# A change to a kernel

A Trainium2 kernel in raw Bass. Each change is traced through the code before it is run; then its result is given, and at the end why.

## The inputs

From the reference program:

~~~python
kernel_name = 'mk_decoder_postln_d1_seqx_r8_cc8c5e'
~~~

The reference program's inputs, by name, type and shape:

~~~text
x: float32 [32, 64, 256]
ctx_2048: float32 [32, 64, 256]
L0_attn_w_project: float32 [768, 256]
L0_attn_w_out: float32 [256, 256]
L0_xattn_Wq: float32 [64, 64]
L0_xattn_bq: float32 [64]
L0_xattn_Wk: float32 [64, 64]
L0_xattn_bk: float32 [64]
L0_xattn_Wv: float32 [64, 64]
L0_xattn_bv: float32 [64]
L0_xattn_Wo: float32 [64, 64]
L0_xattn_bo: float32 [64]
L0_ffn_w1: float32 [1024, 256]
L0_ffn_b1: float32 [1024]
L0_ffn_ln_g: float32 [1024]
L0_ffn_ln_b: float32 [1024]
L0_ffn_w2: float32 [256, 1024]
L0_ffn_b2: float32 [256]
~~~

## The kernel

This version passes the check below. Parts that the changes do not touch are left out, as marked.

~~~python
import itertools
from contextlib import ExitStack
import numpy as np
import concourse.bass as bass
from concourse import mybir
ALU = mybir.AluOpType
ACT = mybir.ActivationFunctionType
AXL = mybir.AxisListType
F32 = mybir.dt.float32
BF16 = mybir.dt.bfloat16
F16 = mybir.dt.float16
P = 128
D = 256
NPAIR = 16
SEQ = 64
SH, SD = 16, 16
XH, XC = 8, 8
INNER = 1024
# ... lines 19 to 46 left out
def build_layer(nc, x, xT, ctx, wpT, woT, xW, xB, rows, w1T, w2T, attn_tables, rotary_tables, out):
    with ExitStack() as outer:
        es = outer
        def sb(name, shape, dt=F32):
            return es.enter_context(nc.sbuf_tensor(name, shape, dt))
        def bank(name, dt=F32):
            return es.enter_context(nc.psum_tensor(name, [P, 2048 // (4 if dt == F32 else 2)], dt))
        def sem(name):
            return es.enter_context(nc.semaphore(name))
# ... lines 56 to 60 left out
        ident, mask = att_tab[:, 0:P], att_tab[:, P:P + SEQ]
# ... lines 62 to 75 left out
        gam, bet, b1r = (row_tab[:, D + INNER * k:D + INNER * (k + 1)] for k in range(3))
# ... lines 77 to 106 left out
        EARLY = 4
        HLO = sb("HLO", [P, EARLY, INNER])
# ... lines 109 to 112 left out
        f_ps, f_sb, xb2 = event("f_ps"), sem("f_sb"), event("xb2")
# ... lines 114 to 172 left out
        W_SUM, W_TOTAL, W_ROUND = 2, 6, 7
# ... lines 174 to 191 left out
        def u_transpose(pe, i, ps):
            wait(pe, u_sb, i, 1)
            for u in range(2):
                for b in range(2):
                    q = 2 * u + b
                    last = nc.tensor.transpose(ps[:, P * q:P * q + P], US[:, b, P * u:P * u + P], ident)
            last.then_inc(ut_ps.sem, 1)
        def att_transpose(pe, i, ps):
            wait(pe, u_nrm, i, 2)
            for u in range(2):
                last = nc.tensor.transpose(ps[:, P * u:P * u + P], AN[:, u].rearrange("p b c -> p (b c)"), ident)
# ... lines 203 to 282 left out
        def f_done(v):
            return 2 * (v + 1) if v < EARLY else EARLY + v + 1
# ... lines 285 to 315 left out
        def _(sp):
# ... lines 317 to 402 left out
            def body(i):
# ... lines 404 to 425 left out
                if W_TOTAL <= i.v < W_TOTAL + 4:
                    load_rows(i.v - W_TOTAL)
# ... lines 428 to 432 left out
        def _(pe):
# ... lines 434 to 468 left out
            def transpose_p(a):
                wait(pe, s_norm, a, 1)
                for g in range(2):
                    ps = use(g_b[2 - g], pt_sb, a, g + 1)
                    for j in range(4):
                        h = 2 * (4 * g + j)
                        last = nc.tensor.transpose(ps[:, P * j:P * j + P],
                                                   SP[:, h:h + 2, :].rearrange("p h s -> p (h s)"), ident)
# ... lines 477 to 531 left out
            def max_transpose(i, b, g):
                ps = use(g_b[g], mt_sb, i, 2 * b + 2)
                wait(pe, mx_red, i, 8 * b + 8)
                nc.tensor.matmul(ps[0:16, 0:P], MX[:, b].rearrange("p e h u -> p (e h u)"), ident,
# ... lines 536 to 560 left out
                                            VA[:, i.p, sc, b].rearrange("p h c -> p (h c)")[:, own:own + 32],
                                            PB[:, (2 * m + j % 2) % 4, j // 2, :],
                                            start=s4 == 0 and sc == 0, stop=s4 == 1 and sc == 1)
                last.then_inc(pv.sem, 1)
            def pv_step(v, m):
                late = int(v >= NPAIR - 2)
                return 16 * v + 2 * m + 2 + late
            def weight_total(g):
                use(g_b[g], Event(s_wq, 0), Pair(0, 0), 1)
                pe.wait_ge(s_wabs, 8)
                pe.wait_ge(s_late, NLATE)
                nc.tensor.matmul(g_b[g][:, 0:8], ones[:], wsum[:].rearrange("p k c -> p (k c)"), start=True, stop=True).then_inc(s_wtot, 1)
            def early_product(v):
                pe.wait_ge(s_tsb, batch_of(v) + 1)
                if v == 0:
                    wait(pe, mx_red, Pair(0, NPAIR - 1), 16)
                for c in range(2):
                    if v > 0:
                        pe.wait_ge(f_sb, f_done(v - 1) - 1 + c)
                    m = first_half(pe, v, c, mx_b[c][:, :])
                m.then_inc(f_ps.sem, 1)
            def idle_products(n):
                for _ in range(n):
                    nc.tensor.matmul(u_b[:, :], identb[:], maskb[:].rearrange("p h s -> p (h s)"), start=True, stop=True)
            pe.wait_ge(ld_wp, 16)
            def body(i):
                prev, nxt, j, a = i.plus(-1), i.plus(1), i.plus(2), i.plus(3)
                for s in range(16):
                    ahead, n = tile_at(i, s + AHEAD)
                    if real(ahead):
                        max_ready(ahead, n)
                        max_head(ahead, n, 0)
                    if real(i):
                        exp_ready(i, s)
                        exp_head(i, s, 0)
                    if real(ahead):
                        max_head(ahead, n, 1)
                    if real(i):
                        exp_head(i, s, 1)
                    if real(prev) and pv_step(prev.v, 7) == 16 * i.v + s:
                        pv_quad(prev, 7)
                    if s == 1 and fresh(a):
                        qk_proj(a, g_b[2])
                    if s == 2 and real(i):
                        max_transpose(i, 1, 0)
                    if s == (2 if i.v >= 0 else 5) and real(j):
                        rotary_proj("q", g_b[1], j)
                    if s == 3 and real(prev):
                        u_transpose(pe, prev, use(g_b[2], u_nrm, prev, 2))
                    if s == 4 and fresh(a):
                        scores(a)
                    if s == 5 and real(prev):
                        att_transpose(pe, prev, use(g_b[2], at_sb, prev, 1))
                    if s == 7 and real(nxt):
                        xv_proj(nxt)
                    if s == 9 and fresh(a):
                        rotary_proj("k", g_b[2], a)
                    if s == 9 and real(prev):
                        x_out_proj(pe, prev, use(g_b[1], ln2, prev, 1))
                    if s == 10 and real(nxt):
                        max_transpose(nxt, 0, 0)
                    if s == 12 and real(i.plus(4)):
                        v_proj(i.plus(4), g_b[0])
                    if s == (12 if i.v >= 0 else 8) and real(a):
# ... lines 625 to 631 stand in the diff
                    if i.v < 0:
                        idle_products({2: 1, 3: 1, 4: 1, 6: 2, 10: 1, 13: 1, 14: 1, 15: 1}.get(s, 0))
                    for n, (turn, step) in enumerate(T_STEPS):
                        if i.v == turn and s == step:
                            pe.wait_ge(s_tab, 4)
                            numbers_transpose(pe, n, use(g_b[2], Event(s_tsb, 0), Pair(0, 0), n + 1)[:, :].bitcast(F16))
                    if i.v == NPAIR - 1 and s in F_STEPS:
                        early_product(F_STEPS.index(s))
                    for m in range(7):
                        if real(i) and pv_step(i.v, m) == 16 * i.v + s:
                            pv_quad(i, m)
            def prologue():
                p0, p1, p2 = (Pair(0, n) for n in range(3))
                qk_proj(p0, g_b[2])
                pe.wait_ge(ld_wv, 16)
                v_proj(p0, mx_b[0])
                rotary_proj("k", e_b[0], p0)
                pe.wait_ge(s_tab, 3)
                scores(p0)
                qk_proj(p1, g_b[2])
                pe.wait_ge(s_init, NINIT)
                idle_products(12)
                transpose_p(p0)
                idle_products(2)
                self_pv(p0)
                idle_products(2)
                out_proj(p0)
                idle_products(2)
                scores(p1)
                v_proj(p1, mx_b[0])
                rotary_proj("q", mx_b[1], p0)
                rotary_proj("k", e_b[1], p1)
                qk_proj(p2, g_b[2])
                idle_products(5)
                transpose_p(p1)
                idle_products(2)
                self_pv(p1)
                idle_products(2)
                out_proj(p1)
                idle_products(2)
# ... lines 672 to 677 stand in the diff
        @block.scalar
        def _(act):
            def qk_copy(a, bank):
                wait(act, qk_ps, a, 1)
                if has(a, 1):
                    wait(act, sc_ps, a.plus(-1), 1)
                    for c in range(2):
                        wait(act, km[c], a.plus(-1), 1)
                nc.scalar.activation(QK[:].rearrange("p c t -> p (c t)"), bank[:, :], ACT.Copy).then_inc(qk_sb.sem, 1)
            def v_copy(a, bank):
                wait(act, vs_ps, a, 1)
                if has(a, 1):
                    act.wait_ge(crossed, 32 * a.v)
                    wait(act, ao_ps, a.plus(-1), 1)
                nc.scalar.activation(VS[:], bank[:, 0:D], ACT.Copy).then_inc(vs_sb.sem, 1)
                for b in range(2):
                    rows = slice(SEQ * b, SEQ * b + SEQ)
                    nc.scalar.activation(VM[rows, b].rearrange("p (j e f) -> p j e f", e=2, f=SD)[:, :, b],
                                         bank[rows, 0:D].rearrange("p (j e f) -> p j e f", e=2, f=SD)[:, :, b],
                                         ACT.Copy).then_inc(vs_sb.sem, 1)
            def self_exp(a, r):
                wait(act, sc_sub, a, 4 - r)
                part_r = SP[:].rearrange("p (c r k) s -> p c r (k s)", c=2, r=2)[:, :, r]
                nc.scalar.activation(part_r, part_r, ACT.Exp, scale=SD ** -0.5).then_inc(s_exp.sem, 1)
            def pt_copy(a):
                for g in range(2):
                    wait(act, pt_ps, a, g + 1)
                    if has(a, 1):
                        wait(act, ao_ps, a.plus(-1), 1)
                    nc.scalar.activation(PT[:, 4 * g:4 * g + 4, :].rearrange("p j t -> p (j t)"),
                                         g_b[2 - g][:, :], ACT.Copy).then_inc(pt_sb.sem, 1)
            def ao_copy(a):
                wait(act, ao_ps, a, 1)
                if has(a, 1):
                    wait(act, op_ps, a.plus(-1), 1)
                nc.scalar.activation(AO[:].rearrange("p c t -> p (c t)"), g_b[2][:, 0:D], ACT.Copy).then_inc(ao_sb.sem, 1)
            def mt_copy(i, b, g):
                wait(act, mt_ps, i, b + 1)
                before = i.plus(b - 1)
                if b == 1 or has(i, 1):
                    act.wait_ge(mrow[before.ring][1 - b], NMROW * (before.rounds + 1))
                nc.scalar.activation(MR[0:16, :], g_b[g][0:16, 0:P], ACT.Copy, scale=-1.0).then_inc(mt_sb.sem, 1)
            def exp_tile(i, n):
                wait(act, e_ps, i, n + 1)
                if has(i, 1) or n >= 4:
                    act.wait_ge(pv.sem, 8 * i.v + n // 2 - 1)
                nc.scalar.activation(PB[:, n % 4].rearrange("p e t -> p (e t)"), e_b[n % 2][:, :], ACT.Exp,
                                     scale=XC ** -0.5).then_inc(e_sb.sem, 1)
            def u_copy(i):
                wait(act, pv, i, 8)
                if has(i, 1):
                    wait(act, ut_ps, i.plus(-1), 1)
                nc.scalar.activation(US[:].rearrange("p s t -> p (s t)"), u_b[:, :], ACT.Copy).then_inc(u_sb.sem, 1)
            def norm1(a):
                wait(act, ln1, a, 6)
                nc.scalar.activation(XALL[:, a.v, :], Y1[:], ACT.Identity, bias=rs1[:, 2:3], scale=rs1[:, 1:2]).then_inc(ln1.sem, 1)
            def xv_copy(v):
                wait(act, xv_ps, v, 1)
                if has(v, 2):
                    wait(act, pv, v.plus(-2), 8)
                act.wait_ge(s_ones, 2)
                nc.scalar.activation(VA[:, v.p].rearrange("p s b h c -> p (s b) h c")[:, :, :, 0:XC],
                                     g_b[1][:, 0:D].rearrange("p (q h c) -> p q h c", q=4, h=XH),
                                     ACT.Copy).then_inc(xv_sb.sem, 1)
# ... lines 742 to 850 left out
        def _(dve):
# ... lines 852 to 898 left out
            def mt_low(i, b, g):
                wait(dve, mt_sb, i, 2 * b + 1)
                nc.vector.scalar_tensor_tensor(out=MR[32:48, :], in0=g_b[g][0:16, 0:P], scalar=-1.0, in1=MR[0:16, :],
                                               op0=ALU.mult, op1=ALU.subtract).then_inc(mt_sb.sem, 1)
            def weight_clip(n, step):
                w, q, k, c = WEIGHTS[n]
                cols = slice(512 * c, 512 * c + 512)
                if step == 0:
                    dve.wait_ge(s_wround, n + 1)
                    nc.vector.tensor_scalar(w[:, cols], w[:, cols], ROUND, 1.0, ALU.subtract, ALU.min).then_inc(s_wclip, 1)
                else:
                    dve.wait_ge(s_wclip, 4 * (n // 2) + n % 2 + 1)
                    nc.vector.tensor_scalar(q[:].rearrange("p k n -> p (k n)")[:, cols], w[:, cols],
                                            -1.0, None, ALU.max).then_inc(s_wclip, 1)
            def early_bias(v):
                wait(dve, f_ps, Pair(0, v), 1)
                dve.wait_ge(ld_rows, 16 * 4)
                for c in range(2):
                    cols = slice(512 * c, 512 * c + 512)
                    nc.vector.scalar_tensor_tensor(out=HLO[:, v, cols], in0=mx_b[c][:, :], scalar=deq1[:, v:v + 1],
                                                   in1=b1r[:, cols], op0=ALU.mult, op1=ALU.add).then_inc(f_sb, 1)
            def weight_scale():
                dve.wait_ge(s_wtot, 1)
                nc.vector.tensor_reduce(wtot[:], g_b[2][:, 0:8].rearrange("p (k c) -> p k c", k=2), AXL.X, ALU.add).then_inc(s_wq, 1)
                dve.wait_ge(s_wq, 1)
                nc.vector.tensor_scalar(wmean[:], wtot[:], 1.0 / (D * INNER), 1e-5, ALU.mult, ALU.max).then_inc(s_wq, 1)
                dve.wait_ge(s_wq, 2)
                nc.vector.reciprocal(winv[:], wmean[:]).then_inc(s_wq, 1)
            ones_rows(nc.vector, 1)
            dve.wait_ge(ld_att, 16)
            for r in range(2):
                own = slice(HALF * r, HALF * r + HALF)
                nc.vector.tensor_copy(identb[own, :].rearrange("p (b t) -> p b t", b=2),
                                      ident[own, own].unsqueeze(1).broadcast_to([HALF, 2, HALF])).then_inc(s_tab, 1)
            nc.vector.tensor_copy(maskb[:], mask.unsqueeze(1).broadcast_to([P, 8, SEQ])).then_inc(s_tab, 1)
            def body(i):
                prev, nxt, j, a = i.plus(-1), i.plus(1), i.plus(2), i.plus(3)
                for s in range(16):
                    ahead, n = tile_at(i, s + AHEAD)
                    if real(ahead):
                        max_tile(ahead, n)
                    if s == 2 and real(i):
                        mt_low(i, 1, 0)
                    if s == (2 if i.v >= 0 else 5) and real(j):
                        rotate("q", g_b[1], j)
                    if s == 3 and real(prev):
                        u_norm(dve, prev, 2)
                    if s == 4 and fresh(a):
                        row_max(a, 1)
                        row_max(a, 0)
                        minus_max(a, 1)
                    if s == 7 and fresh(a):
                        minus_max(a, 0)
                    if s == (9 if i.v >= 0 else 4) and real(a):
                        self_sum(a)
                    if s == 9 and real(a) and not fresh(a):
                        rotate("k", e_b[1], a)
                    if s == 10 and real(nxt):
                        mt_low(nxt, 0, 0)
                    if s == 10 and fresh(a):
                        rotate("k", g_b[2], a)
                    if s == 10 and real(prev):
                        norm2_stats(dve, prev, 1)
                    if s == 14 and real(prev):
# ... lines 963 to 969 stand in the diff
                    if s in (5, 6, 7, 8) and i.v in (NPAIR - 3, NPAIR - 1):
                        factor(dve, i.v // (NPAIR - 1), s - 5)
                    if i.v == NPAIR - 1 and s - 1 in F_STEPS:
                        early_bias(F_STEPS.index(s - 1))
                    if s == 1 and W_ROUND <= i.v - 1 < W_ROUND + 4:
                        for step in range(2):
                            for piece in range(2):
                                weight_clip(2 * (i.v - 1 - W_ROUND) + piece, step)
            def prologue():
                p0, p1, p2 = (Pair(0, n) for n in range(3))
                k_mask(dve, nc.vector, p0, 0, km)
                row_max(p0, 1)
                row_max(p0, 0)
                minus_max(p0, 1)
                minus_max(p0, 0)
                rotate("k", e_b[0], p0)
                self_sum(p0)
                self_norm(dve, nc.vector, p0)
                nc.vector.tensor_copy(identh[:], ident).then_inc(s_tab, 1)
                norm1_stats(p0)
                row_max(p1, 1)
                row_max(p1, 0)
                minus_max(p1, 1)
                minus_max(p1, 0)
                rotate("q", mx_b[1], p0)
                self_sum(p1)
                self_norm(dve, nc.vector, p1)
                rotate("k", e_b[1], p1)
                norm1_stats(p1)
                row_max(p2, 1)
                row_max(p2, 0)
                minus_max(p2, 1)
                minus_max(p2, 0)
            prologue()
            bodies(dve, body)
        @block.gpsimd
        def _(pool):
            for t, v in ((epsc, EPS), (half, -0.5)):
                nc.gpsimd.memset(t[:], v).then_inc(s_init, 1)
            nc.gpsimd.memset(VM[:], 0.0).then_inc(s_init, 1)
            for half_cols, v in ((0, 1.0), (1, 0.0)):
                nc.gpsimd.memset(VA[:].rearrange("p a s b h (z c) -> p (a s b h) z c", z=2)[:, :, half_cols], v).then_inc(s_ones, 1)
            for t, v in ((ones, 1.0), (halves, -0.5), (rnd, ROUND), (rnd16, ROUND16), (nrnd16, -OFF16)):
                nc.gpsimd.memset(t[:], v).then_inc(s_late, 1)
            pool.wait_ge(s_ones, 2)
            pool.wait_ge(s_late, NLATE)
            pool.wait_ge(s_init, NINIT)
            ones_rows(nc.gpsimd, 0)
            pool.wait_ge(s_pad[0], 2)
            pool.wait_ge(ld_att, 16)
            def prologue():
                p0, p1, p2 = (Pair(0, n) for n in range(3))
                k_mask(pool, nc.gpsimd, p0, 1, km)
                split_parts(pool, nc.gpsimd, "k", p0)
                for c in range(2):
                    k_mask(pool, nc.gpsimd, p1, c, km)
                rstd(pool, ln1, p0, mv1, rs1)
                split_parts(pool, nc.gpsimd, "q", p0)
                for c in range(2):
                    k_mask(pool, nc.gpsimd, p2, c, km)
                split_parts(pool, nc.gpsimd, "k", p1)
            def row_parts(steps):
                mid, low, own = slice(32, 64), slice(64, 96), slice(0, 96)
                for k in steps:
# ... lines 1034 to 1094 left out
        HHI = sb("HHI", [P, NPAIR - EARLY, INNER])
# ... lines 1096 to 1107 left out
        zs, zg, n_ps, ymax, sqr = event("zs"), event("zg"), event("n_ps"), event("ymax"), event("sqr")
        mom, DG = sb("mom", [P, 2, 6]), sb("DG", [P, 2, P])
        eps3, s_eps, s_rz = sb("eps3", [P, 3]), sem("s_eps"), sem("s_rz")
        s_base, s_root, fac = sem("s_base"), sem("s_root"), event("fac", 4)
        qd, q2_ps, q2_sb, z_ps = event("qd"), event("q2_ps"), event("q2_sb"), event("z_ps")
        zn, zshift, on = event("zn", 3), event("zshift"), event("on")
        st_o = [sem(f"st_o{p}") for p in range(2)]
        b1_banks = outer.enter_context(ExitStack())
        es = b1_banks
        t_b = [bank(f"t_b{n}", F16) for n in range(2)]
        f_b = [es.enter_context(nc.psum_tensor(f"f_b{n}", [P, INNER], F32)) for n in range(2)]
        b1_banks.close()
        es = outer
        tail_banks.close()
        n_b = [es.enter_context(nc.psum_tensor(f"n_b{n}", [P, INNER], F32)) for n in range(3)]
        r_b, z_b = bank("r_b", F16), bank("z_b")
        block = es.enter_context(nc.Block())
        last = Pair(0, NPAIR - 1)
        TURNS2 = NPAIR + 8
        def row_h(i):
            return HLO[:, i.v, :] if i.v < EARLY else HHI[:, i.v - EARLY, :]
        def pair_at(t, lag):
            return Pair(0, t - lag) if 0 <= t - lag < NPAIR else None
        LAG_G, LAG_N, LAG_Z = 1, 4, 6
        DRAIN = NPAIR + LAG_G
        LATE, AHEAD_G = NPAIR - 4, 4
        @block.scalar
        def _(act):
            def first_value(v):
                act.wait_ge(f_sb, f_done(v))
                i = Pair(0, v)
                nc.scalar.activation(row_h(i), row_h(i), ACT.Silu).then_inc(silu.sem, 1)
            def second_value(i):
                wait(act, silu, i, 1)
                nc.scalar.activation(row_h(i), row_h(i), ACT.Gelu).then_inc(gelu.sem, 1)
            def second_values(t):
                if i := pair_at(t, 4):
                    wait(act, ymax, i, 1)
                    if has(i, 1):
                        wait(act, sqr, i.plus(-1), 1)
                    nc.scalar.activation(SQ[:], n_b[i.ring][:, :], ACT.Square, scale=INNER ** -0.5,
                                         accum_out=mom[:, t % 2, 3:4]).then_inc(sqr.sem, 1)
                j = pair_at(t, 5)
                if j:
                    wait(act, fac, j, 3)
                    if has(j, 2):
                        wait(act, q2_ps, j.plus(-2), 1)
                    nc.scalar.activation(Q2[:, j.p, :], n_b[j.ring][:, :], ACT.Copy, bias=ROUND16,
                                         scale=sc[:, j.v, 6:7]).then_inc(qd.sem, 1)
                if (i := pair_at(t, 2)) and i.v != NPAIR - 1:
                    wait(act, shift, i, 1)
                    nc.scalar.activation(row_h(i)[:, SPLIT:], row_h(i)[:, SPLIT:], ACT.Identity, bias=nmh[:, i.p, 0:1],
                                         scale=root[:, (i.v + LAG_G) % 4, 0:1]).then_inc(zs.sem, 1)
                if (i := pair_at(t, 0)) and i.v >= AHEAD_G:
                    second_value(i)
                if j:
                    wait(act, q2_ps, j, 1)
                    if has(j, 2):
                        wait(act, z_ps, j.plus(-2), 1)
                    nc.scalar.activation(Q2T[:, j.p].rearrange("p k t -> p (k t)"), r_b[:, :],
                                         ACT.Copy, bias=-OFF16).then_inc(q2_sb.sem, 1)
            for v in range(LATE):
                first_value(v)
                if v == 0:
# ... lines 1172 to 1180 stand in the diff
            for t in range(TURNS2):
                second_values(t)
                if t == 2:
                    first_value(LATE)
                if t == 3:
                    for v in range(LATE + 1, NPAIR):
                        first_value(v)
        @block.gpsimd
        def _(pool):
            def power(t, cols, lags, done):
                if not any(pair_at(t, lag) for lag in lags):
                    pool.sem_inc(s_root, 1)
                    return
                if LAG_G in lags and (i := pair_at(t, LAG_G)):
                    wait(pool, hn, i, 3)
                if LAG_N in lags and (i := pair_at(t, LAG_N)):
                    wait(pool, sqr, i, 1)
                if LAG_Z in lags and (i := pair_at(t, LAG_Z)):
                    wait(pool, zn, i, 3)
                nc.gpsimd.tensor_tensor(base[:, t % 2, cols], mom[:, t % 2, 1::2][:, cols], eps3[:, cols], ALU.add).then_inc(s_eps, 1)
                powers.append(t)
                pool.wait_ge(s_eps, len(powers))
                nc.gpsimd.tensor_tensor(root[:, t % 4, cols], base[:, t % 2, cols], halves[:, cols], ALU.pow).then_inc(done, 1)
            def row_out(z):
                wait(pool, zshift, z, 1)
                if has(z, 2):
                    pool.wait_ge(st_o[z.p], 16 * z.uses)
                nc.gpsimd.tensor_scalar(O[:, z.p, :], Z[:, z.ring, :], root[:, (z.v + LAG_Z) % 4, 2:3], nmz[:, z.p, 0:1],
                                        ALU.mult, ALU.add).then_inc(on.sem, 1)
            def upper_product(i):
                wait(pool, zs, i, 1)
                nc.gpsimd.tensor_tensor(row_h(i)[:, SPLIT:], row_h(i)[:, SPLIT:], gam[:, SPLIT:], ALU.mult).then_inc(zg.sem, 1)
            def turn(t):
                z, i = pair_at(t, LAG_Z + 1), pair_at(t, 2)
                if z and t < DRAIN:
                    row_out(z)
                if i:
                    pool.wait_ge(s_root, t)
                    if has(i, 2):
                        wait(pool, n_ps, i.plus(-2), 1)
                    nc.gpsimd.tensor_scalar(DG[:, i.p, :], ident, root[:, (t - 1) % 4, 0:1], None, ALU.mult).then_inc(s_dg.sem, 1)
                if t >= DRAIN:
                    if pair_at(t, LAG_N):
                        power(t, slice(1, 2), (LAG_N,), s_root)
                    if z:
                        row_out(z)
                    if pair_at(t, LAG_Z):
                        power(t, slice(2, 3), (LAG_Z,), s_rz)
                else:
                    power(t, slice(0, 3), (LAG_G, LAG_N, LAG_Z), s_root)
                if i and i.v != NPAIR - 1:
                    upper_product(i)
            powers = []
            nc.gpsimd.memset(eps3[:], EPS).then_inc(s_base, 1)
            add_row(pool, 12)
            add_row(pool, 13)
            rstd(pool, ln2, last, mv2, rs2)
            wait(pool, ln2, last, 6)
            nc.gpsimd.tensor_scalar(XALL[:, last.v, :], Y2[:], rs2[:, 1:2], rs2[:, 2:3], ALU.mult, ALU.add).then_inc(ln2.sem, 1)
            mean_power(pool, 2)
            quantise(pool, 14)
            quantise(pool, 15)
            add_row(pool, 14)
            add_row(pool, 15)
            for t in range(TURNS2):
                turn(t)
        @block.tensor
        def _(pe):
            def first_product(v):
                i = Pair(0, v)
                pe.wait_ge(s_tsb, batch_of(v) + 1)
                if v - 2 >= EARLY:
                    pe.wait_ge(f_sb, f_done(v - 2))
                for c in range(2):
                    m = first_half(pe, v, c, f_b[i.p][:, 512 * c:512 * c + 512])
                m.then_inc(f_ps.sem, 1)
            def row_sum(i):
                if has(i, 3):
                    wait(pe, qd, i.plus(-3), 1)
                for c in range(2):
                    nc.tensor.matmul(n_b[i.ring][:, 512 * c:512 * c + 512], sel[:], BP[:, 512 * c:512 * c + 512],
                                     start=True, stop=False)
            def row_product(i):
                wait(pe, s_low, i, 1)
                wait(pe, s_dg, i, 1)
                if i.v != NPAIR - 1:
                    wait(pe, zg, i, 1)
                low = INNER if i.v == NPAIR - 1 else SPLIT
                for c in range(2):
                    for stat, cols in ((DG[:, i.p, :], slice(512 * c, min(512 * c + 512, low))),
                                       (ident, slice(max(512 * c, low), 512 * c + 512))):
                        if cols.start < cols.stop:
                            m = nc.tensor.matmul(n_b[i.ring][:, cols], stat, row_h(i)[:, cols], start=False,
                                                 stop=cols.stop == 512 * c + 512)
                m.then_inc(n_ps.sem, 1)
            def numbers(j):
                wait(pe, qd, j, 1)
                if has(j, 1):
                    wait(pe, q2_sb, j.plus(-1), 1)
                for k in range(8):
                    m = nc.tensor.transpose(r_b[:, P * k:P * k + P], low_half(Q2[:, j.p, P * k:P * k + P]), identh[:])
                m.then_inc(q2_ps.sem, 1)
            def second_product(j):
                wait(pe, q2_sb, j, 1)
                if has(j, 1):
                    wait(pe, zn, j.plus(-1), 1)
                for k in range(8):
                    m = nc.tensor.matmul(z_b[:, 0:D], Q2T[:, j.p, k, :], w2q[:, k, :], start=k == 0, stop=k == 7)
                m.then_inc(z_ps.sem, 1)
            u_transpose(pe, last, g_b[1])
            for v in range(EARLY, NPAIR):
                first_product(v)
                if v == EARLY:
                    numbers_transpose(pe, 3, t_b[0])
# ... lines 1295 to 1325 stand in the diff
            def first_bias(v):
                i = Pair(0, v)
                wait(dve, f_ps, i, 1)
                nc.vector.scalar_tensor_tensor(out=row_h(i), in0=f_b[i.p][:], scalar=deq1[:, v:v + 1],
                                               in1=b1r, op0=ALU.mult, op1=ALU.add).then_inc(f_sb, 1)
            def row_ceiling(f, prev):
                nc.vector.tensor_scalar(sc[:, f.v, 4:5], sc[:, f.v, 1:2], prev[:, 1:2], 1e-5,
                                        ALU.mult, ALU.max).then_inc(fac.sem, 1)
            def row_inverse(f):
                wait(dve, fac, f, 1)
                nc.vector.reciprocal(sc[:, f.v, 5:6], sc[:, f.v, 4:5]).then_inc(fac.sem, 1)
            def row_factors(f, prev):
                wait(dve, fac, f, 2)
                nc.vector.tensor_scalar(sc[:, f.v, 6:7], sc[:, f.v, 5:6], prev[:, 1:2], 127.0,
                                        ALU.mult, ALU.mult).then_inc(fac.sem, 1)
                nc.vector.tensor_scalar(sc[:, f.v, 7:8], sc[:, f.v, 4:5], wmean[:, 1:2], 1.0 / 127.0,
                                        ALU.mult, ALU.mult).then_inc(fac.sem, 1)
            def lower_columns(g, t):
                low = INNER if g.v == NPAIR - 1 else SPLIT
                nc.vector.scalar_tensor_tensor(out=row_h(g)[:, 0:low], in0=row_h(g)[:, 0:low], scalar=mom[:, (t - 1) % 2, 0:1],
                                               in1=gam[:, 0:low], op0=ALU.subtract, op1=ALU.mult).then_inc(s_low.sem, 1)
            def shift_h(g, t, prev):
                if has(g, 2):
                    wait(dve, zs, g.plus(-2), 1)
                nc.vector.tensor_scalar(nmh[:, g.p, 0:1], mom[:, (t - 1) % 2, 0:1], prev[:, 0:1], -1.0,
                                        ALU.mult, ALU.mult).then_inc(shift.sem, 1)
            def shift_z(o, t, prev):
                if has(o, 2):
                    wait(dve, on, o.plus(-2), 1)
                nc.vector.tensor_scalar(nmz[:, o.p, 0:1], mom[:, (t - 1) % 2, 4:5], prev[:, 2:3], -1.0,
                                        ALU.mult, ALU.mult).then_inc(zshift.sem, 1)
            def row_max_abs(j):
                wait(dve, n_ps, j, 1)
                nc.vector.tensor_reduce(sc[:, j.v, 1:2], n_b[j.ring][:, :], AXL.X, ALU.max,
                                        apply_absolute_value=True).then_inc(ymax.sem, 1)
            def z_sum(z):
                wait(dve, z_ps, z, 1)
                wait(dve, xb2, z, 1)
                if has(z, 3):
                    wait(dve, on, z.plus(-3), 1)
                nc.vector.scalar_tensor_tensor(out=Z[:, z.ring, :], in0=z_b[:, 0:D], scalar=sc[:, z.v, 7:8],
                                               in1=XALL[:, z.v, :], op0=ALU.mult, op1=ALU.add).then_inc(zn.sem, 1)
            def z_stats(z):
                wait(dve, zn, z, 1)
                nc.vector.bn_stats(stz[:, z.p, :], Z[:, z.ring, :]).then_inc(zn.sem, 1)
            def z_moments(z, t):
                wait(dve, zn, z, 2)
                nc.vector.bn_aggr(mom[:, t % 2, 4:6], stz[:, z.p, :]).then_inc(zn.sem, 1)
            def turn(t):
                i, j, z = pair_at(t, LAG_G), pair_at(t, 3), pair_at(t, LAG_Z)
                if t > LAG_G:
                    dve.wait_ge(s_root, t)
                f, g, o = pair_at(t, LAG_N + 1), pair_at(t, LAG_G + 1), pair_at(t, LAG_Z + 1)
                prev = root[:, (t - 1) % 4, :]
                if f:
                    row_ceiling(f, prev)
                if g and g.v != NPAIR - 1:
                    shift_h(g, t, prev)
                if f:
                    row_inverse(f)
                if o:
                    shift_z(o, t, prev)
                if f:
                    row_factors(f, prev)
                if i:
                    wait(dve, gelu, i, 1)
                    for c in range(2):
                        nc.vector.bn_stats(sth[:, i.p, 6 * c:6 * c + 6], row_h(i)[:, 512 * c:512 * c + 512]).then_inc(hn.sem, 1)
                if z:
                    z_sum(z)
                if i:
                    wait(dve, hn, i, 2)
                    nc.vector.bn_aggr(mom[:, t % 2, 0:2], sth[:, i.p, :]).then_inc(hn.sem, 1)
                if z:
                    z_stats(z)
                    z_moments(z, t)
                if g:
                    lower_columns(g, t)
                if j:
                    row_max_abs(j)
            def drain(t):
                j, z, prev = pair_at(t, 3), pair_at(t, LAG_Z), root[:, (t - 1) % 4, :]
                if f := pair_at(t, LAG_N + 1):
                    dve.wait_ge(s_root, t)
                    row_ceiling(f, prev)
                    row_inverse(f)
                    row_factors(f, prev)
                if g := pair_at(t, LAG_G + 1):
                    lower_columns(g, t)
                if o := pair_at(t, LAG_Z + 1):
                    if t > DRAIN:
                        dve.wait_ge(s_rz, t - DRAIN)
                    shift_z(o, t, prev)
                if j and j.v == NPAIR - 1:
                    row_max_abs(j)
                if z:
                    z_sum(z)
                    z_stats(z)
                    z_moments(z, t)
                if j and j.v != NPAIR - 1:
                    row_max_abs(j)
            nc.vector.memset(mom[:], 1.0).then_inc(s_base, 1)
            u_norm(dve, last, 1)
            for v in range(EARLY, NPAIR - 2):
                first_bias(v)
                if v == EARLY + 1:
# ... lines 1432 to 1442 stand in the diff
                (turn if t < DRAIN else drain)(t)
                if t in (1, 2):
                    first_bias(NPAIR - 3 + t)
        @block.sync
        def _(sp):
            for n in range(NPAIR):
                j = Pair(0, n)
                wait(sp, on, j, 1)
                sp.dma_start(out[j.v], O[:, j.p, :]).then_inc(st_o[j.p], 16)
            for p in range(2):
                sp.wait_ge(st_o[p], 16 * (NPAIR // 2))
def kernel(x, ctx_2048, L0_attn_w_project, L0_attn_w_out, L0_xattn_Wq, L0_xattn_bq, L0_xattn_Wk, L0_xattn_bk,
           L0_xattn_Wv, L0_xattn_bv, L0_xattn_Wo, L0_xattn_bo, L0_ffn_w1, L0_ffn_b1, L0_ffn_ln_g, L0_ffn_ln_b,
           L0_ffn_w2, L0_ffn_b2):
    import concourse.bacc as bacc
    from concourse.bass_utils import run_bass_kernel_spmd
    def flat(a):
        return np.ascontiguousarray(np.asarray(a))
    x = np.asarray(x)
    def by_parity(c):
        return c.reshape(HH, 2, XC).transpose(1, 2, 0).reshape(-1)
    chan = np.arange(XH * XC).reshape(XH, XC)
    plain = by_parity(chan)
    swap = by_parity(chan.reshape(XH, 2, XC // 2)[:, ::-1].reshape(XH, XC))
    inv_freq = (np.float32(1.0) / np.float32(10000.0) ** (np.arange(0, XC, 2, dtype=np.float32) / np.float32(XC)))
    angle = np.arange(D, dtype=np.float32)[:, None] * inv_freq[None, :].astype(np.float32)
    angle = np.concatenate([angle, angle], axis=-1).T
    sign = np.where(np.arange(XC) < XC // 2, -1.0, 1.0).astype(np.float32)[:, None]
    cos = np.tile(np.repeat(np.cos(angle), 2 * HH, axis=0), (2, 1))
    sin = np.tile(np.repeat(np.sin(angle) * sign, 2 * HH, axis=0), (2, 1))
    mask = np.where(np.arange(SEQ)[None, :] > (np.arange(P) % SEQ)[:, None], MASK, 0.0)
    kmask = (np.arange(P)[:, None] % HALF) // SD == np.arange(4)[None, :]
    weights = {"qA": np.asarray(L0_xattn_Wq)[plain], "qB": np.asarray(L0_xattn_Wq)[swap],
               "kA": np.asarray(L0_xattn_Wk)[plain], "kB": np.asarray(L0_xattn_Wk)[swap],
               "v": np.asarray(L0_xattn_Wv), "o": np.asarray(L0_xattn_Wo)}
    biases = {"qA": np.asarray(L0_xattn_bq)[plain], "qB": np.asarray(L0_xattn_bq)[swap],
              "kA": np.asarray(L0_xattn_bk)[plain], "kB": np.asarray(L0_xattn_bk)[swap],
              "v": np.asarray(L0_xattn_bv), "o": np.asarray(L0_xattn_bo)}
    split = np.arange(2 * XC * 2 * HH).reshape(2 * XC, 2, HH).transpose(1, 0, 2).reshape(2, 64)
    packed = np.arange(64).reshape(2, HH, XC).transpose(1, 0, 2).reshape(-1)
    cross_w, cross_b = np.zeros((P, len(XW), P), np.float32), np.zeros((P, len(XBIAS)), np.float32)
    for b in range(2):
        own = np.arange(64 * b, 64 * b + 64)
        for k, n in enumerate(XW):
            cross_w[64 * b:64 * b + 64, k, split[b] if n in ROTATED else own] = weights[n].T[packed] if n == "o" else weights[n].T
        for k, n in enumerate(XBIAS):
            cross_b[split[b] if n in ROTATED else own, k] = biases[n][packed] if n == "v" else biases[n]
    arrays = {
        "x": flat(x).reshape(NPAIR, P, D),
        "xT": flat(x.reshape(NPAIR, P, 2, P).transpose(0, 3, 2, 1)),
        "ctx": flat(ctx_2048).reshape(NPAIR, P, D),
        "wpT": flat(np.asarray(L0_attn_w_project).T), "woT": flat(np.asarray(L0_attn_w_out).T),
        "xW": cross_w, "xB": cross_b,
        "rows": flat(np.concatenate([np.asarray(v) for v in (L0_ffn_b2, L0_ffn_ln_g, L0_ffn_ln_b, L0_ffn_b1)])),
        "w1T": flat(np.asarray(L0_ffn_w1).T), "w2T": flat(np.asarray(L0_ffn_w2).T),
        "attn_tables": np.concatenate([np.eye(P), mask, kmask], axis=1).astype(np.float32),
        "rotary_tables": np.stack([cos, sin], axis=1).astype(np.float32),
    }
    nc = bacc.Bacc("TRN2", target_bir_lowering=False, num_devices=1)
    aps = {n: nc.dram_tensor("in_" + n, a.shape, mybir.dt.from_np(a.dtype), kind="ExternalInput").ap()
           for n, a in arrays.items()}
    aps["out"] = nc.dram_tensor("out_y", (NPAIR, P, D), F32, kind="ExternalOutput").ap()
    build_layer(nc, **aps)
    result = run_bass_kernel_spmd(nc, [{"in_" + n: a for n, a in arrays.items()}], core_ids=[0])
    return result.results[0]["out_y"].reshape(x.shape)
~~~

## The check

Each version is built for the chip and then run in the instruction-level simulator with its race detector on. The run must end, and the outputs must be finite and agree with the reference within bounds. A version can fail by a data race, a semaphore race, a deadlock, NaN or inf, wrong values, a read of memory that it has not written, or a refusal by the build. The simulator fills memory that was never written with NaN and refuses most reads of bytes that still belong to an earlier tile.

## Change 1, to the kernel above

~~~diff
--- before.py
+++ after.py
@@ -625,7 +625,7 @@
                         transpose_p(a)
                     if s == (13 if i.v >= 0 else 9) and real(a):
                         self_pv(a)
-                    if s == 13 and i.v == W_TOTAL:
+                    if s == 14 and i.v == W_TOTAL:
                         weight_total(2)
                     if s == (15 if i.v >= 0 else 11) and real(a):
                         out_proj(a)
@@ -672,6 +672,7 @@
                 scores(p2)
                 v_proj(p2, e_b[0])
                 rotary_proj("k", e_b[1], p2)
+                idle_products(5)
             prologue()
             bodies(pe, body)
             pv_quad(Pair(0, NPAIR - 1), 7)
@@ -963,7 +964,7 @@
                         norm2_max(dve, prev)
                     if s == 15 and real(a):
                         norm1_stats(a)
-                    if s == 14 and i.v == W_TOTAL:
+                    if s == 15 and i.v == W_TOTAL:
                         weight_scale()
                     if s == 1 and i.v in (NPAIR - 3, NPAIR - 1):
                         mean_square(dve, i.v // (NPAIR - 1))
@@ -1172,9 +1173,9 @@
                     at_copy(act, last, 0)
                 if v == 1:
                     numbers_copy(act, 3, t_b[0])
-                if v == 3:
+                if v == EARLY + 1:
                     square_sum(act, last)
-                if v == 9:
+                if v == LATE - 1:
                     numbers_copy(act, 4, t_b[1])
             for v in range(AHEAD_G):
                 second_value(Pair(0, v))
@@ -1295,31 +1296,33 @@
                     att_transpose(pe, last, g_b[0])
                 if v == EARLY + 1:
                     x_out_proj(pe, last, g_b[1])
-                if v == EARLY + 6:
+                if v == NPAIR - 3:
                     numbers_transpose(pe, 4, t_b[1])
-            def idle_sums(n, r):
+            def idle_sums(n, b):
                 for _ in range(n):
-                    nc.tensor.matmul(n_b[r][:, 0:512], ident, gam[:, 0:512], start=True, stop=True)
+                    nc.tensor.matmul(b[:, 0:512], ident, gam[:, 0:512], start=True, stop=True)
             pe.wait_ge(s_bp, NBP)
             for t in range(TURNS2):
                 i = pair_at(t, 3)
                 if i and i.v == 0:
-                    idle_sums(7, 0)
+                    idle_sums(7, n_b[0])
                 if i and i.v in (1, 2):
                     pe.wait_ge(f_sb, f_done(NPAIR - 3 + i.v))
                 if i:
                     row_sum(i)
                 if t >= NPAIR + 4:
-                    idle_sums(1, 1)
+                    idle_sums(1, n_b[1])
                 if i and i.v == NPAIR - 1:
                     row_product(i)
+                if t in (4, 5):
+                    idle_sums(2 * t - 7, z_b)
                 if j := pair_at(t, 6):
                     second_product(j)
                 if i and i.v != NPAIR - 1:
                     row_product(i)
                 if j := pair_at(t, 5):
                     if t >= NPAIR + 3:
-                        idle_sums(1, 1)
+                        idle_sums(1, n_b[1])
                     numbers(j)
         @block.vector
         def _(dve):
@@ -1432,11 +1435,12 @@
                     norm2_stats(dve, last, 1)
                 if v == EARLY + 3:
                     norm2_max(dve, last)
+                if v == EARLY + 4:
                     mean_square(dve, 2)
-                if v == EARLY + 4:
+                if v == EARLY + 5:
                     factor(dve, 2, 0)
                     factor(dve, 2, 1)
-                if v == EARLY + 5:
+                if v == EARLY + 6:
                     factor(dve, 2, 2)
                     factor(dve, 2, 3)
             for t in range(TURNS2):
~~~

### Trace

1. Hunks in order.
 - PE `body`: `weight_total(2)` moves from s 13 to s 14 of turn 6 (bank `g_b[2]`, `s_wabs`, `s_late`, `s_wtot`, `s_wq`).
 - PE `prologue`: `idle_products(5)` is added at the end (`u_b`).
 - DVE `body`: `weight_scale()` moves from s 14 to s 15 (`s_wtot`, `s_wq`, `wtot`, `wmean`, `winv`).
 - ACT tail: `square_sum` moves from v 3 to v 5, `numbers_copy(4)` from v 9 to v 11.
 - PE tail: `numbers_transpose(4)` moves from v 10 to v 13. `idle_sums` takes a bank. New idle matmuls go into `z_b` at t 4 and 5.
 - DVE tail: `mean_square(dve, 2)` moves from v 7 to v 8, and the factor pairs move from 8 and 9 to 9 and 10.

2. `weight_total` in turn 6. PE now issues `transpose_p` at s 12, `self_pv` at s 13, `weight_total` at s 14 and `out_proj` at s 15. The bank `g_b[2]` holds the product that `ao_copy` reads (`g_b[2][:, 0:D]`). `weight_total` goes through `use(g_b[g], Event(s_wq, 0), Pair(0, 0), 1)`, the same ledger call as its neighbours, so it takes the bank over after its last reader. Nothing printed for the attention steps falls between s 13 and s 14 on that bank. The matmul still waits `s_wabs` 8 and `s_late` NLATE, and coming later cannot unmeet those.

3. Can the new DVE order close a cycle? At s 15 DVE now runs `norm1_stats(a)` first and then `weight_scale()`. `norm1_stats` needs `out_proj(a)`. PE issues `out_proj` after `weight_total`, and `weight_total` waits only on the earlier bank reader (ACT), `s_wabs` and `s_late`. A cycle would need `out_proj` to take `g_b[2]`, because it would then wait for `s_wq` 1 from a `weight_scale` that sits behind `norm1_stats`. The body of `out_proj` is left out. Its transposes have already released `g_b[1]`, which is a possible bank, but the line is not printed. This stays a small open risk. The next printed user of `g_b[2]` is `qk_proj` at turn 7 s 1, and it meets `s_wq` 1 normally.

4. Consumers of `winv`. `weight_clip` waits `s_wround`. The rounding begins at `W_ROUND` = 7, one turn after, and `W_ROUND <= i.v - 1` puts the clip at turn 8. The three `s_wq` increments keep their order and their waits 1 and 2. The shift of one step changes no count.

5. The five idle products write `u_b` from `identb` and `maskb`. The same helper runs earlier in the prologue after `s_tab` 3, so both operands are written by then. The first real product into `u_b` comes later on PE with its start flag, and no `u_copy` has run. The Trainium skill's PSUM page says matmul writes land in issue order. Closed.

6. ACT tail, `square_sum` at v 5. `first_value(5)` waits f_sb 4+5+1 = 10. DVE produces 8 early increments and then first_bias(4) and first_bias(5), giving 10. In that stretch DVE needs only PE products. `mean_square` now sits behind first_bias(8), where f_sb is 13. Should it wait for `square_sum`, that needs f_sb 10, which is already given. No cycle. The factors 0,1 come at v 9 and 2,3 at v 10, inside `range(4, 14)`, so all four steps still run once in order. Pool's `mean_power(pool, 2)` and its quantise steps simply come later. The scratch that `square_sum` writes is not printed.

7. Batch 4. PE runs first_product(13), then `numbers_transpose(4)`, then first_product(14). first_product(v) waits `s_tsb` at batch_of(v)+1. If pair 13 belonged to batch 4, PE would block on its own later transpose. `batch_of` is not printed. Pool calls `quantise(pool, 14)` and `quantise(pool, 15)` after `mean_power(pool, 2)`, so group 2 is pairs 14 and 15. With factor groups 0 and 1 at turns 13 and 15, pair 13 belongs to an earlier group. batch_of(13) = 3 fits, and first_product(14) is then the first to wait for 5.

8. ACT side of batch 4. `numbers_copy(4)` follows first_value(11), with f_sb 16. PE reaches the transpose after first_product(13), which waits f_done(11) = 16, met by first_bias(11). first_product(12) needs 15. DVE does not wait on ACT there except through step 6. After the copy, ACT runs second_value(0..3), of which DVE turns 1 and 2 need the first two. DVE then runs first_bias(14) after turn 1 and first_bias(15) after turn 2, giving f_sb 19 and 20. ACT waits for 17 at t 2 and for up to 20 at t 3. first_product(15) waits f_done(13) = 18, given in the DVE loop. The chain ends without a loop.

9. The new matmuls into `z_b`: at t 4, 2·4−7 = 1; at t 5, 3. The operands `ident` and `gam[:, 0:512]` are those of the other idle sums. The output is 512 fp32, one bank. `z_b` is first written for use by `second_product` at t 6 with start at k 0, on the same engine and behind them, and DVE reads only after `z_ps`. The open `row_sum` groups lie in `n_b`, other banks.

10. Whose old bytes does `z_b` cover? `n_b` (6 banks), `r_b` and `z_b` fill the space of `t_b` (2), `f_b` (4) and two tail banks. The code waits f_done(14) before row_sum(1) into `n_b[1]` and f_done(15) before row_sum(2) into `n_b[2]`. Those two waits match exactly `n_b[1]` over `f_b[0]` and `n_b[2]` over `f_b[1]`, with `t_b` under `n_b[0]`. Then `r_b` and `z_b` lie on the tail banks, `g_b[0]` and `g_b[1]`.

11. The alternative is tail banks at the bottom, which puts `z_b` on the upper half of `f_b[1]`. At t 4 PE has waited only for f_sb 19, and first_bias(15) gives 20, so the idle matmul would race that read. The allocator is not printed. Under that placement the wait at i.v == 1 would guard nothing, so step 10 is the better reading.

12. With `z_b` on a `g_b` bank, its last reader is the last pair's norm2 work on DVE. That feeds `ln2`, `XALL`, quantise(15) and `s_tsb` 5, which PE waited for before first_product(14). The access is therefore ordered before t 4.

13. The remaining `idle_sums` calls pass `n_b[0]` and `n_b[1]`, the same banks as before.

14. No certain fault appears. Possible ones are the bank under `z_b` at t 4 (a race) and the bank of `out_proj` (a deadlock). The riskiest new access is the single idle matmul at t 4, closed by the pairing of f_done waits with `n_b` and by the `s_tsb` wait. A pass is expected.

Verdict before the run: it passes the check (chance of passing: 74 in 100).

### Result

The version failed with a data race.

~~~text
PsumBankConflict: PSUM bank conflict (core 0): PE WRITE(z_b) and the earlier DVE READ(f_b1) both use PSUM bank 7, partitions 0-31, and nothing orders them: the earlier instruction is DVE instruction #667 and engine PE is only synchronized with DVE instructions through #666.
Prior Instruction I-9424 : DVE TensorScalarPtr wait:S[f_ps]>=16 out=[dt.float32@HHI_set+11264:[[12288, 128], [1, 1024]]] in=[dt.float32@f_b1_set:[[1024, 128], [1, 1024]], dt.float32@deq1_set+15:[[16, 128], [1, 1]], dt.float32@row_tab_set+2304:[[3328, 128], [1, 1024]]] op0=AluOpType.mult reverse0=False op1=AluOpType.add reverse1=False apply_transpose=False is_tensor_scalar_addr=False is_scalar_tensor_tensor=True is_tensor_tensor_scan=False negate_second_output=False  update:S[f_sb]++1
Current Instruction I-8900 :  PE Matmult out=[dt.float32@z_b_set:[[512, 128], [1, 512]]] in=[dt.float32@row_tab_set+256:[[3328, 128], [1, 512]], dt.float32@att_tab_set:[[196, 128], [1, 128]]] start_tensor_calc=True stop_tensor_calc=True tile_size=(128, 128) tile_position=(0, 0) 
~~~

## Trying a fix

Step 11 found this fault. DVE #667, with `f_ps` 16 and `deq1_set+15`, is `first_bias(15)` reading `f_b1` in bank 7; I-8900 is the `z_b` idle matmul at t 4, after `f_sb` 19 only. It needs 20.

~~~diff
--- before.py
+++ after.py
@@ -1316,4 +1316,5 @@
                     row_product(i)
                 if t in (4, 5):
+                    pe.wait_ge(f_sb, f_done(NPAIR - 1))
                     idle_sums(2 * t - 7, z_b)
                 if j := pair_at(t, 6):
~~~

The count 20 comes from `first_bias(15)` itself, so its read of `f_b1` ends before the idle write. DVE reaches it after turn 2, which needs no PE product of t 4, so no cycle appears. The following `row_product(1)` already waits for `s_low` from DVE turn 3, behind that read. At t 5 the wait is already met. A fault later in the tail, hidden by this stop, remains the main risk. Chance of passing: 90 in 100.

The patched version passed the check.

The run confirms that waiting for `f_done(NPAIR - 1)` before the idle matmul cures the fault and that the check finds no second one behind it; the patched version was not run on a chip. The t 4 idle matmul gives up its overlap with `first_bias(15)`. At t 5 the wait adds no order, since the `i.v` 2 wait asks for the same count. Moving the t 4 call behind `row_product(1)` should also serve, through its `s_low` wait; that version was not run.

## Why change 1 failed

The Trainium skill's PSUM page states the rule: a TensorE write and a VectorE read on one bank and quadrant at once raise `PSUM_COLLISION`, and such reads mostly return wrong data. A chip whose two accesses overlap would be harmed. So would one on which the idle write lands before the read: `z_b` fills bank 7, the second half of `f_b[1]`, and would replace columns 512 to 1023 of the product that `first_bias(15)` has yet to read. Before the change, `z_b` was first written at t 6, behind the t 5 wait for `f_done(15)`, so these lines were already ordered.

The trace in hindsight. Step 10 went wrong: "Those two waits match exactly `n_b[1]` over `f_b[0]`". It inferred addresses from waits. The printed scopes speak for the other layout: `t_b` and `f_b` are entered while the tail banks are still open, and `tail_banks.close()` comes before `n_b`, `r_b`, `z_b`. Two held banks, likely `g_b[0]` and `g_b[1]`, plus 2 + 4 fill banks 0 to 7 with `f_b[1]` last; then 6 + 1 + 1 restart from 0 and put `z_b` last, on 7. The opening of `tail_banks` is left out, so the other bank numbers are inferred; the message itself gives bank 7 for both `z_b` and `f_b1`.

Step 11 named exactly this race and dismissed it because the wait at `i.v == 1` "would guard nothing". A redundant wait proves no layout. In this layout both waits still come before a reuse at t = 5: the wait for 19 covers `first_bias(14)`, the last reader of `f_b[0]`, before `row_sum` writes `n_b[2]` there, and the wait for 20 covers `first_bias(15)` before `numbers(0)` writes `r_b` over `f_b[1]`. Step 12 rests on the same false placement, and so does step 14, which calls the idle matmul at t 4 closed.

The deadlock left open in step 3 is absent: the patched version keeps that order and passed.

To carry over. When an added matmul writes a PSUM tensor earlier than its first former use, derive its bank from the order in which scopes open and close, and check that the write is by then ordered behind the last access to the tensor that held the bank before, for example by a wait for that access's own count or for that of a later compute instruction or drain on the same engine.
